# A change to a kernel

A Trainium2 kernel in raw Bass. Each change is traced through the code before it is run; then its result is given, and at the end why.

## The inputs

From the reference program:

~~~python
kernel_name = 'mk_perceiver_d1_seqx_r2_88ca54'
~~~

The reference program's inputs, by name, type and shape:

~~~text
x: float32 [8, 64, 512]
ctx_1024: float32 [8, 512, 512]
L0_xattn_w_cq: float32 [512]
L0_xattn_b_cq: float32 []
L0_xattn_w_c: float32 [512]
L0_xattn_b_c: float32 []
L0_xattn_w_q: float32 [512]
L0_xattn_b_q: float32 []
L0_xattn_W_l: float32 [512, 2048]
L0_xattn_b_l: float32 [512]
L0_attn_Wqkv_w: float32 [1536, 512]
L0_attn_Wqkv_b: float32 [1536]
L0_attn_conv_w: float32 [512, 512, 3]
L0_attn_conv_b: float32 [512]
L0_attn_out_w: float32 [512, 512]
L0_attn_out_b: float32 [512]
L0_ffn_gate_w: float32 [14, 512]
L0_ffn_w1: float32 [14, 512, 1024]
L0_ffn_b1: float32 [14, 1024]
L0_ffn_w2: float32 [14, 1024, 512]
L0_ffn_b2: float32 [14, 512]
~~~

## The kernel

This version passes the check below. Parts that the changes do not touch are left out, as marked.

~~~python
from contextlib import ExitStack
import concourse.bass as bass
from concourse import mybir
F32 = mybir.dt.float32
F32R = mybir.dt.float32r
I32 = mybir.dt.int32
U32 = mybir.dt.uint32
BF16 = mybir.dt.bfloat16
ALU = mybir.AluOpType
ACT = mybir.ActivationFunctionType
AX = mybir.AxisListType
P = 128
B, S = 8, 64
# ... lines 14 to 16 left out
N = B * S
NT = N // P
H, DH = 16, 32
HR = P // DH
E, F = 14, 1024
FT = F // P
MAX_BLOCKS = E + (2 * N - 1) // P + 1
OVER = MAX_BLOCKS - E
MORE = N // P - 1
ROW_BLOCKS = E + E * MORE + 1
# ... lines 27 to 35 left out
def perceiver_kernel(nc, t, out):
    ctx = ExitStack()
    with ctx:
# ... lines 39 to 48 left out
        ones = sb("ones", [P, E * MORE])
        ones_bf = sb("ones_bf", [P, P], BF16); before_bf = sb("before_bf", [P, P], BF16)
        before = sb("before", [P, P])
        expert_row_i = sb("expert_row_i", [P, E], I32); over_row_i = sb("over_row_i", [P, OVER], I32)
# ... lines 53 to 57 left out
        over_row = sb("over_row", [P, OVER])
# ... lines 59 to 71 left out
        w2, w2_lo = overlaid("w2", "w2_lo", [P, 2, FT * D])
# ... lines 73 to 95 left out
        A2, A2r = overlaid("A2", "A2r", [P, 3 * KT * N + KT * B * (S + 2)])
        zero_rows = A2[:, 7680:8192]
        cwT = A2[:, 0:2048].rearrange("p (k n) -> p k n", k=KT)
        c2qT, ccT, cqT = (A2[:, at:at + D].rearrange("p (k n) -> p k n", k=KT) for at in (2048, 2560, 3072))
# ... lines 100 to 111 left out
        conv_hi = (q_hi, k_hi, cn_hi)
        conv_lo = w1_lo[:, :, :].rearrange("p a (k n) -> p (a k) n", n=D)[:, KT:4 * KT, :]
        sco = w2[:, 1, 2048:4096].rearrange("p (u r k) -> p u r k", u=2, k=S)
        prb = A2[:, 2048:4096].rearrange("p (u r k) -> p u r k", u=2, k=S)
        prT = A2[:, 4096:6144].rearrange("p (u c n) -> p u c n", u=2, n=P)
        xg = A2[:, 0:1024].rearrange("p (u d) -> p u d", u=2)
        hpre = A2[:, 2048:3072]
        hT = A2[:, 3072:5120].rearrange("p (u f n) -> p u f n", u=2, f=FT)
        ysb = A2[:, 5120:6144].rearrange("p (u d) -> p u d", u=2)
        att_f, att_r = overlaid("att_f", "att_r", [P, 2 * Q])
        att = att_f[:, 0:Q]
        attT = att_f[:, Q:2 * Q].rearrange("p (k n) -> p k n", k=KT); c2q = sb("c2q", [P, D])
        slot_row_i = c2q[:, 0:P].bitcast(I32)
        over_e, over_r = (c2q[:, at:at + E * MORE] for at in (2 * P, 2 * P + P // 2))
        over_e_i, over_r_i = over_e.bitcast(I32), over_r.bitcast(I32)
        st = sb("st", [P, NT, 6]); mv = sb("mv", [P, NT, 2])
        sd = sb("sd", [P, NT]); rstd = sb("rstd", [P, NT])
        nmax = sb("nmax", [P, NT]); asum = sb("asum", [P, NT]); arec = sb("arec", [P, NT])
        msum = sb("msum", [P, NT])
        mT = sb("mT", [1, 2, S]); mmax = sb("mmax", [1, 2]); msb = sb("msb", [1, 2])
        batt = sb("batt", [P, NT, 2]); q2cT = sb("q2cT", [P, KT, B])
        hmax = sb("hmax", [P, H]); hsum = sb("hsum", [P, 2, H]); hrec = sb("hrec", [P, 2, H])
        lg = sb("lg", [P, NT, E]); lgc = sb("lgc", [P, NT, E]); lneg = sb("lneg", [P, NT]); top2 = sb("top2", [P, NT, 2])
        lsum = sb("lsum", [P, NT])
        top = sb("top", [P, NT, 8]); topi = sb("topi", [P, NT, 8], U32); topf = sb("topf", [P, NT, 2])
        wsum = sb("wsum", [P, NT]); wk = sb("wk", [P, NT, 2])
        oh = sb("oh", [P, 2, NT, E]); wsel = sb("wsel", [P, NT, E])
        wtmp = sb("wtmp", [P, NT, E]); wselT = sb("wselT", [ROWS3, NT, P], F32R)
        sel = sb("sel", [P, NT, E], BF16); sel_before = sb("sel_before", [P, NT, E], BF16)
        offset = sb("offset", [P, E]); beyond = sb("beyond", [P, E]); level = sb("level", [P, MORE])
        more = sb("more", [P, E, MORE]); made = sb("made", [P, E, MORE]); far = sb("far", [P, E])
        slot = sb("slot", [P, E])
        slot_c = sb("slot_c", [P, 2, E]); key = sb("key", [P, E, MORE]); base_slot = sb("base_slot", [P, 2])
        slot_k = sb("slot_k", [P, 2, NT]); slot_i = sb("slot_i", [P, 2, NT], I32)
        rank = sb("rank", [P, 2]); rel, inb, ww = (sb(v, [P, 2, 2, NT]) for v in ("rel", "inb", "ww")); lpos = sb("lpos", [P, 2, NT]); lw = sb("lw", [P, 2, NT]); wgot = sb("wgot", [P, 2, NT])
        G = 3 * FT // 4
        CH = G // 2
        c_hi_all = c_hi[:, :, :].rearrange("p k n -> p (k n)")
        w2_hi = [[A2r[:, 6144:7168], A2r[:, 7168:8192], wqkv_lo_flat[:, 4096:5120]],
                 [c_hi_all[:, 0:1024], c_hi_all[:, 1024:2048], wqkv_lo_flat[:, 5120:6144]]]
        h_hi = [v[:, 0:G * P].rearrange("p (f n) -> p f n", f=G) for v in (A2r[:, 1024:2048], att_r[:, :])]
        h_lo = A2r[:, 3072:5120].rearrange("p (u f n) -> p u f n", u=2, f=FT)[:, :, 0:G, :]
        c_hi_flat = c_hi[:, :, :].rearrange("p k n -> p (k n)")
        c_raw_flat = c_raw[:, :, :].rearrange("p k n -> p (k n)")
        ahead = [[wqkv_lo_flat[:, 0:F], wqkv_lo_flat[:, F:2 * F], A2r[:, 0:F], A2r[:, F:2 * F]],
                 [c_hi_flat[:, 0:F], c_hi_flat[:, F:2 * F],
                  w1_lo[:, 1, 2 * F:3 * F], w1_lo[:, 1, 3 * F:4 * F]]]
        ahead_raw = [[wqkv_flat[:, 0:F], wqkv_flat[:, F:2 * F], A2[:, 0:F], A2[:, F:2 * F]],
                     [c_raw_flat[:, 0:F], c_raw_flat[:, F:2 * F],
                      w1[:, 1, 2 * F:3 * F], w1[:, 1, 3 * F:4 * F]]]
        ahead_hi = [[wqkv_lo_flat[:, (2 + k) * F:(3 + k) * F] for k in range(KT)],
                    [w1_lo[:, 0, 0:F], w1_lo[:, 0, F:2 * F], w1_hi[:, 1, 2 * F:3 * F], w1_hi[:, 1, 3 * F:4 * F]]]
        wsel3 = att_f[:, 0:NT * ROWS3].rearrange("p (t e) -> p t e", t=NT)
        spread_rows = (attT[:, :, :], att[:, :].rearrange("p (t n) -> p t n", t=NT))
        slots_c = A2[:, 4096:4096 + 2 * (NT - 1) * E].rearrange("p (c t e) -> p c t e", c=2, t=NT - 1)
        bm, bv = (A2[:, at:at + OVER * E * MORE].rearrange("p (o i) -> p o i", o=OVER) for at in (4096, 4608))
        cnt = c2q[:, 3 * P:3 * P + NT * 2 * E].rearrange("p (t e) -> p t e", t=NT)
        blk_f = sb("blk_f", [P, 2, MAX_BLOCKS]); blk_i = sb("blk_i", [P, 2, MAX_BLOCKS], I32)
        steps = sb("steps", [P, 4])
        np_f = sb("np_f", [P, 4]); np_s = sb("np_s", [P, 2]); pairs_i = sb("pairs_i", [P, 2], I32)
        b1_sb = sb("b1_sb", [P, 2, FT])
        banks = ctx.enter_context(nc.psum_tensor("banks", [P, 8, 512], F32))
        pb = [banks[:, i, :] for i in range(8)]
        Z = pb[0:4]
        SC, TR, CQ, MI = pb[4:8]
        FB, PT, TB, PS, PO = pb[0:2], pb[2:4], pb[4], banks[:, 5:7, :], pb[7]
        LG = pb[6][:, 0:E]
        CNT = pb[5]
        HALF = (pb[4][:, 0:D // 2], pb[5][:, 0:D // 2])
        HP, HT, XT, YP = (pb[0:2], pb[2:4]), pb[4:6], pb[6], pb[7]
        XF = pb[2:4]
        x_in = [sem(f"x_in{n}") for n in range(NT)]
        qkv_high, qk_low, c_low = map(sem, ("qkv_high", "qk_low", "c_low"))
        wl_high, wl_low = sem("wl_high"), sem("wl_low")
        part_high = [sem(f"part_high{q}") for q in range(4)]; part_low = [sem(f"part_low{q}") for q in range(4)]
        conv_high, conv_low, pool_low, o_low = map(sem, ("conv_high", "conv_low", "pool_low", "o_low"))
        part_taken = sem("part_taken")
        q2c_taken, widths_in, score_params_in = sem("q2c_taken"), sem("widths_in"), sem("score_params_in")
        first_psum = sem("first_psum")
        wqkv_in, conv_in, wo_in, params_in = map(sem, ("wqkv_in", "conv_in", "wo_in", "params_in"))
        ctxT_in, ctxN_in = sem("ctxT_in"), sem("ctxN_in")
        wl_in = [sem(f"wl_in{i}") for i in range(4)]
        wl_first_in = [sem(f"wl_first_in{i}") for i in range(2)]
        w1_in, w2_in, b1_in = ([sem(f"{w}_in{u}") for u in range(2)] for w in ("w1", "w2", "b1"))
        consts, pool_step = sem("consts"), sem("pool_step")
        dve_step = sem("dve_step")
        normed, var_ready, root_ready = sem("normed"), sem("var_ready"), sem("root_ready")
        cT_psum, cT_ready, cw_ready = sem("cT_psum"), sem("cT_ready"), sem("cw_ready")
        s_psum, nmax_ready, exp_done, r_psum = map(sem, ("s_psum", "nmax_ready", "exp_done", "r_psum"))
        aT_psum, aT_ready, cq_psum, c2q_ready = map(sem, ("aT_psum", "aT_ready", "cq_psum", "c2q_ready"))
        c2qT_psum, c2qT_ready, cc_ready = map(sem, ("c2qT_psum", "c2qT_ready", "cc_ready"))
        m_ready, mT_psum, msub_ready, mexp_done = map(sem, ("m_ready", "mT_psum", "msub_ready", "mexp_done"))
        mn_ready, mn_psum, batt_ready, q2c_psum = map(sem, ("mn_ready", "mn_psum", "batt_ready", "q2c_psum"))
        cqT_ready, z_psum, pads_ready = sem("cqT_ready"), sem("z_psum"), sem("pads_ready")
        v_ready, fill_taken = sem("v_ready"), sem("fill_taken")
        filled = sem("filled")
        vx_in = [sem(f"vx_in{n}") for n in range(NT)]
        half_scored, sc_psum, sub_ready, pexp_done = map(sem, ("half_scored", "sc_psum", "sub_ready", "pexp_done"))
        hrec_ready, pr_ready, pT_psum, pT_ready = map(sem, ("hrec_ready", "pr_ready", "pT_psum", "pT_ready"))
        o_psum, o_ready, out_psum, out_taken = map(sem, ("o_psum", "o_ready", "out_psum", "out_taken"))
        lg_psum, lg_taken, lexp_done = map(sem, ("lg_psum", "lg_taken", "lexp_done"))
        top_ready = sem("top_ready")
        before_ready, last_psum, last_taken = sem("before_ready"), sem("last_psum"), sem("last_taken")
        count_taken = sem("count_taken")
        lastT_psum, last_ready, slot_row_made = sem("lastT_psum"), sem("last_ready"), sem("slot_row_made")
        sel_ready, count_psum, wsel_ready, wselT_psum = map(sem, ("sel_ready", "count_psum", "wsel_ready", "wselT_psum"))
        slots_ready, blocks_ready, scattered = map(sem, ("slots_ready", "blocks_ready", "scattered"))
        zero_made, rows_zeroed = sem("zero_made"), sem("rows_zeroed")
        gather_turn, spread_ready = sem("gather_turn"), sem("spread_ready")
        ahead_in = [sem(f"ahead_in{i}") for i in range(4)]
        next_in = [sem(f"next_in{u}") for u in range(2)]
# ... lines 223 to 270 left out
        def _(sp):
# ... lines 272 to 315 left out
            sp.dma_start(A2[:, 0:2 * F].rearrange("p (k f) -> p k f", k=2), first[0][:, 2:4]).then_inc(ahead_in[1], 16)
# ... lines 317 to 320 left out
            sp.dma_start(w2[:, 0, :].rearrange("p (k f) -> p k f", k=FT),
# ... lines 322 to 330 left out
            sp.dma_start(w2[:, 1, :].rearrange("p (k f) -> p k f", k=FT),
# ... lines 332 to 339 left out
            for u in range(2):
# ... lines 341 to 343 left out
                sp.dma_start(w2[:, u, :].rearrange("p (k f) -> p k f", k=FT),
# ... lines 345 to 349 left out
            def load_w2(b, u):
                e = expert_of(sp, b)
                sp.dma_start(w2[:, u, :].rearrange("p (k f) -> p k f", k=FT),
# ... lines 353 to 378 left out
        def _(act):
# ... lines 380 to 387 left out
            def copy_cT(l, n):
                act.wait_ge(cT_psum, NT * l + n + 1)
                nc.scalar.activation((c_hi if l == 1 else cT)[:, :, tile(n)], turn_bank(l, n)[:, :].rearrange(
                    "p (k n) -> p k n", k=KT), ACT.Copy).then_inc(cT_ready, 1)
            def widen_first():
                act.wait_ge(widths_in, 32)
                act.wait_ge(cT_ready, 1)
# ... lines 395 to 400 left out
            def high_part(part, n):
                if part == 0:
                    act.wait_ge(cT_ready, n + 1)
# ... lines 404 to 576 left out
            copy_prT(4)
            take(piece("conv", 1, 3))
            split_ahead(1, range(1))
            exponentials(6)
            copy_prT(5)
            copy_prT(6)
            copy_cT(2, 0)
            exponentials(7)
            root(1)
            copy_prT(7)
            copy_cT(2, 1)
            split_ahead(1, range(1, 2))
            root(2)
            copy_cT(2, 2)
            root(3)
            copy_cT(2, 3)
            act.wait_ge(o_psum, 4 * NT)
            split_ahead(1, range(2, KT))
            for n in range(NT):
                exp_logits(n)
            def gelu(b, u, loaded, first=False):
                act.wait_ge(hT_psum, b + 1)
                for f in range(FT):
                    if f == 0:
                        act.wait_ge(b1_in[u], loaded)
                    ins = nc.scalar.activation(hT[:, u, f, :], HT[f // 4][:, tile(f % 4)], ACT.Gelu,
                                               bias=b1_sb[:, u, f:f + 1])
                    if f == G - 1 and not first:
                        ins.then_inc(gelu_half, 1)
                ins.then_inc(gelu_done, 1)
                if not first:
                    act.wait_ge(gelu_half, b + 1)
                    nc.scalar.activation(h_hi[u], hT[:, u, 0:G, :], ACT.Copy).then_inc(h_high, 1)
            def high_w2(b, u, loaded):
                act.wait_ge(w2_in[u], loaded)
                for i in range(CH):
                    at = slice(2 * i * D, 2 * (i + 1) * D)
                    nc.scalar.activation(w2_hi[u][i], w2[:, u, at], ACT.Copy).then_inc(w2_high, 1)
            def store_first(b, u):
                act.wait_ge(y_taken, b + 2)
                act.dma_start(rows_dram[b * P:(b + 1) * P, :], ysb[:, u, :]).then_inc(y_free[u], 16)
            def store_y(b, u, turn=None):
                row = rows_of(act, b)
                if turn is not None:
                    act.wait_ge(y_psum, b + 3)
                    act.wait_ge(y_free[u], 16 * turn)
                    nc.scalar.activation(ysb[:, u, :], YP[:, :], ACT.Copy).then_inc(y_taken, 1)
                act.wait_ge(y_taken, b + 2)
                act.dma_start(rows_dram.rearrange("(b p) d -> b p d", p=P)[bass.ds(row, 1)]
                              .rearrange("o p d -> p (o d)"), ysb[:, u, :]).then_inc(y_free[u], 16)
            split_hi(0, next_in[0], 16, range(2, KT))
            gelu(0, 0, 16, True)
# ... lines 629 to 636 stand in the diff
            store_first(1, 1)
            high_w2(2, 0, 32)
            gelu(2, 0, 32)
            pairs = pair_count(act)
            with act.Fori(2, pairs) as i:
                for u in range(2):
                    split_hi(u, w1_in[u], 16 * i, range(KT))
                    if u == 0:
                        high_w2(2 * i - 1, 1, 16 * i)
                    else:
                        high_w2(2 * i, 0, 16 * i + 16)
                    store_y(2 * i - 2 + u, u, i)
                    if u == 0:
                        gelu(2 * i - 1, 1, 16 * i)
                    else:
                        gelu(2 * i, 0, 16 * i + 16)
            last = act.value_load(pairs_i[0:1, 1:2], min_val=E // 2 - 1, max_val=MAX_BLOCKS // 2 - 1)
            gelu(2 * last + 1, 1, 16 * last + 16, True)
            act.wait_ge(y_free[1], 16 * last + 16)
            for c in range(2):
                act.wait_ge(half_psum, c + 1)
                nc.scalar.activation(ysb[:, 1, c * D // 2:(c + 1) * D // 2], HALF[c], ACT.Copy).then_inc(half_taken, 1)
                if c == 0:
                    act.wait_ge(lastT_psum, 2)
                    nc.scalar.activation(last_wT[:, 1], XT[:, :].rearrange("p (t n) -> p t n", t=NT),
                                         ACT.Copy).then_inc(half_taken, 1)
        @block.gpsimd
        def _(pool):
            nc.gpsimd.memset(ident[:, :], 0.0).then_inc(pool_step, 1)
            nc.gpsimd.memset(before[:, :], 1.0).then_inc(pool_step, 1)
            nc.gpsimd.memset(causal[:, :], 0.0).then_inc(pool_step, 1)
            pool.wait_ge(pool_step, 3)
            nc.gpsimd.affine_select(out=ident[:, :], in_=ident[:, :], pattern=[[-1, P]], compare_op=ALU.not_equal,
                                    fill=1.0, base=0, channel_multiplier=1).then_inc(consts, 1)
            pool.wait_ge(consts, 1)
            nc.gpsimd.affine_select(out=before[:, :], in_=before[:, :], pattern=[[1, P]], compare_op=ALU.is_gt,
                                    fill=0.0, base=0, channel_multiplier=-1).then_inc(consts, 1)
            for j in range(2):
                pool.wait_ge(consts, 2 + j)
                v = causal[S * j:S * (j + 1), :]
                nc.gpsimd.affine_select(out=v, in_=v, pattern=[[-1, S]], compare_op=ALU.is_ge, fill=MASKED,
                                        base=0, channel_multiplier=1).then_inc(consts, 1)
            pool.wait_ge(consts, 4)
            nc.gpsimd.memset(ones[:, :], 1.0).then_inc(consts, 1)
            nc.gpsimd.memset(ones_bf[:, :], 1.0).then_inc(consts, 1)
            nc.gpsimd.memset(batt[:, :, :], 0.0).then_inc(consts, 1)
            nc.gpsimd.iota(expert_row_i[:, :], pattern=[[1, E]], base=0, channel_multiplier=0).then_inc(consts, 1)
            pool.wait_ge(consts, CONSTS - 1)
            nc.gpsimd.iota(over_row_i[:, :], pattern=[[1, OVER]], base=1, channel_multiplier=0).then_inc(consts, 1)
            nc.gpsimd.memset(zero_rows, 0.0).then_inc(zero_made, 1)
            nc.gpsimd.memset(b2_r[:, :].bitcast(F32), 0.0).then_inc(zero_made, 1)
            pool.wait_ge(s_psum, 1)
# ... lines 689 to 712 left out
            nc.gpsimd.iota(over_e_i, pattern=[[1, E], [0, MORE]], base=0, channel_multiplier=0).then_inc(slot_row_made, 1)
            nc.gpsimd.iota(over_r_i, pattern=[[-1, E * MORE]], base=E * MORE, channel_multiplier=0).then_inc(slot_row_made, 1)
# ... lines 715 to 751 left out
        def _(dve):
# ... lines 753 to 800 left out
            def widen(n):
                dve.wait_ge(cT_ready, n + 1)
# ... lines 803 to 870 left out
            def low_c(n):
                dve.wait_ge(cT_ready, NT + n + 1)
# ... lines 873 to 953 left out
            link(nc.vector.tensor_scalar(beyond[:, :], expert_row[:, :], float(P * (MORE - 1)), float(P * (E - 1)),
                                         ALU.mult, ALU.add))
            link(nc.vector.tensor_scalar(level[:, :], over_row[:, 0:MORE], float(P), None, ALU.mult))
# ... lines 957 to 976 left out
            def take_out(m):
                n = m % NT
                dve.wait_ge(o_psum, 2 * m + 2)
                for w in range(2):
# ... lines 981 to 986 left out
                    nc.vector.tensor_tensor(dst, src, bias, ALU.add).then_inc(o_ready, 1)
                if m >= NT:
                    return
                for w in range(2):
                    dve.wait_ge(o_ready, 2 * m + w + 1)
# ... lines 992 to 1046 left out
            def place(n):
                pos = cnt[:, n, 0:E]
                link(nc.vector.scalar_tensor_tensor(far[:, :], pos, float(P), beyond[:, :], ALU.is_ge, ALU.mult))
                link(nc.vector.tensor_tensor(slot[:, :], pos, offset[:, :], ALU.add))
                link(nc.vector.tensor_tensor(slot[:, :], slot[:, :], far[:, :], ALU.add))
                link(nc.vector.tensor_tensor(slot_c[:, :, :], oh[:, :, n, :],
                                             slot[:, :].unsqueeze(1).to_broadcast([P, 2, E]), ALU.mult))
                link(nc.vector.tensor_reduce(slot_k[:, :, n], slot_c[:, :, :], AX.X, ALU.add))
                nc.vector.tensor_copy(slot_i[:, :, n], slot_k[:, :, n]).then_inc(slots_ready, 1)
# ... lines 1056 to 1069 left out
            def list_blocks():
                upto = cnt[:, NT - 1, E:2 * E]
                link(nc.vector.tensor_tensor(more[:, :, :], upto.unsqueeze(2).to_broadcast([P, E, MORE]),
                                             level[:, :].unsqueeze(1).to_broadcast([P, E, MORE]), ALU.is_gt))
                flat = [v[:, :, :].rearrange("p e q -> p (e q)") for v in (made, more, key)] + [over_e, over_r]
                link(nc.vector.tensor_tensor_scan(flat[0], ones[:, :], flat[1], 0.0, ALU.mult, ALU.add))
                for c in range(4):
                    link(nc.vector.tensor_scalar(np_f[:, c:c + 1], made[:, E - 1, MORE - 1:MORE], 2.0 * c, None,
# ... lines 1078 to 1083 left out
                link(nc.vector.tensor_tensor(bm, over_row[:, :].unsqueeze(2).to_broadcast([P, OVER, E * MORE]),
                                             flat[2].unsqueeze(1).to_broadcast([P, OVER, E * MORE]), ALU.is_equal))
                for i in range(2):
                    link(nc.vector.tensor_tensor(bv, bm, flat[3 + i].unsqueeze(1).to_broadcast([P, OVER, E * MORE]),
                                                 ALU.mult))
                    link(nc.vector.tensor_reduce(blk_f[:, i, E:MAX_BLOCKS], bv, AX.X, ALU.add))
# ... lines 1090 to 1142 left out
            low_conv(0)
            low_conv(1)
            softmax(1)
            low_conv(2)
            sums(1)
            low_conv(3)
            dve.wait_ge(rows_zeroed, 16)
            take_out(0)
            low_conv(4)
            low_conv(5)
            softmax(2)
            sums(2)
            take_out(1)
            softmax(3)
            sums(3)
            for n in range(NT):
                add_out_bias(n)
            dve.wait_ge(slot_row_made, 3)
            link(nc.vector.tensor_copy(slot_row[:, :], slot_row_i))
            link(nc.vector.tensor_copy(over_e, over_e_i))
            link(nc.vector.tensor_copy(over_r, over_r_i))
            take_out(2)
            split_lo_ahead(0, range(2))
            take_out(3)
            softmax(4)
            split_lo_ahead(0, range(2, 3))
            sums(4)
            softmax(5)
            sums(5)
            take_out(4)
            softmax(6)
            split_lo_ahead(0, range(3, KT))
            sums(6)
            finish(0)
            take_out(5)
            norm(0)
            softmax(7)
            finish(1)
            take_out(6)
            sums(7)
            take_logits(0)
            variance(1)
            choose(0)
            after_choice(0)
            norm_by_root(1)
            finish(2)
            take_counts(0)
            variance(2)
            spread(0)
            take_out(7)
            take_logits(1)
# ... lines 1194 to 1204 stand in the diff
            spread(1)
            take_counts(2)
            spread(2)
            take_logits(3)
            choose(3)
            take_counts(3)
            spread(3)
            take_xT(0, 0)
            after_choice(3)
            place_rest()
            take_xT(1, 1)
            split_lo_ahead(1, range(1))
            split_lo_ahead(1, range(1, KT))
            def take_h(b, u):
                dve.wait_ge(h_psum, b + 1)
                if not isinstance(b, int) or b:
                    dve.wait_ge(hT_psum, b)
                for c in range(2):
                    nc.vector.tensor_copy(hpre[:, c * 512:(c + 1) * 512], HP[u][c][:, :]).then_inc(hpre_ready, 1)
            def routing_shares():
                dve.wait_ge(lexp_done, 2 * NT)
                link(nc.vector.reciprocal(lsum[:, :], lsum[:, :]))
                link(nc.vector.tensor_tensor(top2[:, :, :], top2[:, :, :], lsum[:, :].unsqueeze(2)
                                             .to_broadcast([P, NT, 2]), ALU.mult))
                link(nc.vector.tensor_reduce(wsum[:, :], top2[:, :, :], AX.X, ALU.add))
                link(nc.vector.tensor_scalar(wsum[:, :], wsum[:, :], 1e-10, None, ALU.max))
                link(nc.vector.reciprocal(wsum[:, :], wsum[:, :]))
                link(nc.vector.tensor_tensor(wk[:, :, :], top2[:, :, :], wsum[:, :].unsqueeze(2)
                                             .to_broadcast([P, NT, 2]), ALU.mult))
                link(nc.vector.tensor_tensor(wtmp[:, :, :], oh[:, 0], wk[:, :, 0:1].to_broadcast([P, NT, E]), ALU.mult))
                link(nc.vector.tensor_tensor(wsel[:, :, :], oh[:, 1], wk[:, :, 1:2].to_broadcast([P, NT, E]), ALU.mult))
                link(nc.vector.memset(wsel3, 0.0))
                for at in (0, 32, 64):
                    ins = nc.vector.tensor_tensor(wsel3[:, :, at:at + E], wsel[:, :, :], wtmp[:, :, :], ALU.add)
                    if at < 64:
                        link(ins)
                ins.then_inc(wsel_ready, 1)
            def low_w2(b, u):
                for i in range(CH):
                    dve.wait_ge(w2_high, CH * b + i + 1)
                    at = slice(2 * i * D, 2 * (i + 1) * D)
                    nc.vector.tensor_tensor(w2_lo[:, u, at], w2[:, u, at], w2_hi[u][i].bitcast(F32), ALU.subtract) \
                        .then_inc(w2_low, 1)
            def low_h(b, u):
                dve.wait_ge(h_high, b + 1)
                nc.vector.tensor_tensor(h_lo[:, u], hT[:, u, 0:G, :], h_hi[u].bitcast(F32), ALU.subtract) \
                    .then_inc(h_low, 1)
            def take_y(b, u, turn):
                dve.wait_ge(y_psum, b + 3)
                dve.wait_ge(y_free[u], 16 * turn)
                nc.vector.tensor_copy(ysb[:, u, :], YP[:, :]).then_inc(y_taken, 1)
# ... lines 1256 to 1317 left out
        def _(pe):
# ... lines 1319 to 1368 left out
            def attend(n):
# ... lines 1370 to 1373 left out
                else:
                    pe.wait_ge(cT_ready, 2)
# ... lines 1376 to 1428 left out
            def fill_conv(slot, g, bank, parts):
# ... lines 1430 to 1432 left out
                if 0 in parts:
                    pe.wait_ge(o_ready, 4 * n + 4)
# ... lines 1435 to 1451 left out
            def fill(*slot, parts=(0, 1)):
# ... lines 1453 to 1460 left out
                if what == "qk":
                    pe.wait_ge(cT_ready, NT + 2 * n + 2)
# ... lines 1463 to 1470 left out
                            mm(onto, wqkv_lo[:, k, tile(f)], c_hi[:, k, tokens], start=False, stop=False)
                        pe.wait_ge(c_low, 2 * n + 2)
                        for k in range(KT):
                            w_hi = qkv_hi[f // KT][:, k, tile(f % KT)]
                            ins = mm(onto, w_hi, c_lo[:, k, tokens], start=False, stop=(k == KT - 1))
                else:
                    pe.wait_ge(c_low, n + 1)
                    pe.wait_ge(qkv_high, 6)
                    for k in range(KT):
                        mm(bank[:, :], c_hi[:, k, tile(n)], v_hi[:, k, :], start=(k == 0), stop=False)
                        mm(bank[:, :], c_lo[:, k, tile(n)], v_hi[:, k, :], start=False, stop=False)
                    pe.wait_ge(pool_low, 2)
                    for k in range(KT):
                        ins = mm(bank[:, :], c_hi[:, k, tile(n)], wqkv_lo[:, k, 2 * D:3 * D], start=False,
                                 stop=(k == KT - 1))
                ins.then_inc(filled, 1)
            def scores(m, half):
                n = m % NT
                if half == 0:
                    if m:
                        pe.wait_ge(sub_ready, m)
                    if m >= NT:
                        last = ("conv", n // 2, KT - 1)
                    else:
                        last = BEFORE[-1] if n < 2 else ("qk", 1, 6)
                    pe.wait_ge(fill_taken, piece(*last) + 1)
                    for b in range(2):
                        mm(PS[:, b, :], ident_bf[:, :], causal_bf[:, :, :].rearrange("p h k -> p (h k)"),
                           start=True, stop=False, skip_group_check=True)
                else:
                    pe.wait_ge(half_scored, m + 1)
                for c in range(KT):
                    for b in range(2):
                        r = 2 * half + b
                        for j in range(2):
                            rows = slice(DH * r, DH * (r + 1))
                            cols = slice(n * P + S * j, n * P + S * (j + 1))
                            at = 2 * P * half + S * c
                            ins = mm(PS[S * j:S * (j + 1), b, at:at + S], qT[rows, c, cols],
                                     kT[rows, c, cols], start=False, stop=True, skip_group_check=True)
                ins.then_inc(sc_psum if half else half_scored, 1)
            def values(m):
                pe.wait_ge(pr_ready, m + 1)
                if m:
                    pe.wait_ge(pT_ready, 2 * m)
                for g in range(2 * HR):
                    ins = nc.tensor.transpose(PT[g // 4][:, tile(g % 4)],
                                              prb[:, m % 2, 2 * g:2 * g + 2, :].rearrange("p h k -> p (h k)"),
                                              ident[:, :])
                ins.then_inc(pT_psum, 1)
            def outputs(m):
# ... lines 1522 to 1528 stand in the diff
                if m < NT:
                    pe.wait_ge(vx_in[n], 32)
                for hp in range(2):
                    for j in range(2):
                        for r in range(HR):
                            for w in range(2):
                                h = HR * (2 * hp + w) + r
                                v = vN if w == j else vX
                                at = 2 * P * w + P * hp + S * j
                                ins = mm(out_bank(w)[DH * r:DH * (r + 1), at:at + S],
                                         v[S * w:S * (w + 1), n, DH * h:DH * (h + 1)],
                                         prT[S * w:S * (w + 1), u, 4 * (r % 2) + 2 * (r // 2) + hp, S * j:S * (j + 1)],
                                         start=True, stop=True)
                ins.then_inc(o_psum, 2)
            def out_project(n, half):
                g = len(FILLS) + n
                if half == 0:
                    if n >= 2:
                        pe.wait_ge(out_taken, n - 1)
                    else:
                        pe.wait_ge(fill_taken, g - 1)
                    pe.wait_ge(o_ready, 2 * (NT + n) + 2)
                    if n == 0:
                        pe.wait_ge(wo_in, 16)
                for k in range(half * KT // 2, (half + 1) * KT // 2):
                    ins = mm(FB[g % 2][:, :], cT[:, k, tile(n)], wo[:, k, :], start=(k == 0), stop=(k == KT - 1))
                if half:
                    ins.then_inc(out_psum, 1)
            def turn_gate(n):
# ... lines 1558 to 1564 stand in the diff
                pe.wait_ge(sub_ready, 2 * NT)
                if n:
                    pe.wait_ge(lg_taken, n)
                for k in range(KT):
                    ins = mm(LG, cT[:, k, tile(n)], gate[:, k, :], start=(k == 0), stop=(k == KT - 1))
                ins.then_inc(lg_psum, 1)
            def counts(n):
                pe.wait_ge(sel_ready, n + 1)
                pe.wait_ge(sub_ready, 2 * NT)
                if n:
                    pe.wait_ge(before_ready, n)
                    pe.wait_ge(count_taken, n)
                for i, own in enumerate((before_bf, ones_bf)):
                    at = i * E
                    if n:
                        mm(CNT[:, at:at + E], ones_bf[:, :], sel_before[:, n, :], start=True, stop=False)
                    ins = mm(CNT[:, at:at + E], own[:, :], sel[:, n, :], start=(n == 0), stop=True)
                ins.then_inc(count_psum, 1)
            fill(*BEFORE[0])
            project(NT - 1, 1)
            project(NT - 1, 3)
            turn_normed(1, NT - 2)
            project(NT - 1, 2).then_inc(z_psum, 1)
            fill(*BEFORE[1])
            fill(*BEFORE[2])
            fill(*BEFORE[3])
            turn_normed(1, NT - 1)
            fill("v", 0)
            scores(0, 0)
            fill("qk", 1, 0)
            scores(0, 1)
            fill("qk", 1, 2)
            scores(1, 0)
            fill("qk", 1, 4)
            scores(1, 1)
            fill("qk", 1, 6)
            values(0)
            fill("v", 1)
            outputs(0)
            scores(2, 0)
            fill("v", 2)
            scores(2, 1)
            values(1)
            fill("v", 3)
            outputs(1)
            scores(3, 0)
            scores(3, 1)
            fill("conv", 0, 0)
            values(2)
            fill("conv", 0, 1)
            outputs(2)
            fill("conv", 0, 2)
            values(3)
            fill("conv", 0, 3)
            outputs(3)
            def dispatch(n, e):
                pe.wait_ge(spread_ready, 2 * n + e + 1)
                if n == 0 and e == 0:
                    pe.wait_ge(pT_ready, 4 * NT)
                    for i in range(2):
                        mm(XF[i][:, :], zero_bf[:, :], causal_bf[:, :, :].rearrange("p h k -> p (h k)"),
                           start=True, stop=False, skip_group_check=True)
                for k in range(KT):
                    ins = mm(XF[e][:, tile(k)], cn[:, n, tile(k)], spread_rows[e][:, n, :],
                             start=False, stop=(n == NT - 1), skip_group_check=True)
                if n == NT - 1:
                    ins.then_inc(xT_psum, 1)
            scores(4, 0)
            fill("conv", 1, 0, parts=(0,))
            scores(4, 1)
            fill("conv", 1, 0, parts=(1,))
            fill("conv", 1, 1)
            scores(5, 0)
            fill("conv", 1, 2)
            scores(5, 1)
            values(4)
            fill("conv", 1, 3)
            outputs(4)
            scores(6, 0)
            scores(6, 1)
            values(5)
            out_project(0, 0)
            out_project(0, 1)
            outputs(5)
            scores(7, 0)
            out_project(1, 0)
            scores(7, 1)
            values(6)
            turn_gate(0)
            out_project(1, 1)
            outputs(6)
            gate_logits(0)
# ... lines 1657 to 1667 stand in the diff
            dispatch(0, 0)
# ... lines 1669 to 1676 stand in the diff
            dispatch(2, 0)
            dispatch(3, 0)
            dispatch(2, 1)
            dispatch(3, 1)
            def turn_x(b, u, loaded):
                pe.wait_ge(xg_in[u], loaded)
                pe.wait_ge(xT_ready, b)
                transposes(XT, xg[:, u, :]).then_inc(xT_psum, 1)
            def hidden(b, u, order=range(KT), done=0):
                pe.wait_ge(xT_ready, b + 1)
                if not isinstance(b, int) or b >= 2:
                    pe.wait_ge(hpre_ready, 2 * b - 2)
                first = isinstance(b, int) and b < 2
                for i, k in enumerate(order):
                    i += done
                    pe.wait_ge(lo_ready, KT * b + i + 1)
                    part = slice(k * F, (k + 1) * F)
                    high = ahead_hi[b][k] if first else w1_hi[:, u, part]
                    low = ahead[b][k] if first else w1_lo[:, u, part]
                    for c in range(2):
                        at = slice(c * 512, (c + 1) * 512)
                        mm(HP[u][c][:, :], xr[:, 0, u, k, :], high[:, at], start=(i == 0), stop=False)
                        mm(HP[u][c][:, :], xr[:, 0, u, k, :], low[:, at], start=False, stop=False)
                        ins = mm(HP[u][c][:, :], xr[:, 1, u, k, :], high[:, at], start=False,
                                 stop=(i == KT - 1))
                if done + len(order) == KT:
                    ins.then_inc(h_psum, 1)
                return ins
            def turn_hidden(b):
                pe.wait_ge(hpre_ready, 2 * b + 2)
                if not isinstance(b, int) or b:
                    pe.wait_ge(gelu_done, b)
                for f in range(FT):
                    ins = nc.tensor.transpose(HT[f // 4][:, tile(f % 4)], hpre[:, tile(f)], ident[:, :])
                ins.then_inc(hT_psum, 1)
            def output(b, u, loaded, between=None):
                pe.wait_ge(gelu_done, b + 1)
                pe.wait_ge(w2_in[u], loaded)
                if not isinstance(b, int) or b:
# ... lines 1716 to 1722 stand in the diff
                else:
                    ins = split_output(YP[:, :], b, u, 0, D, between)
                ins.then_inc(y_psum, 1)
            def split_output(onto, b, u, at, width, between=None):
                for f in range(G, FT):
                    mm(onto, hT[:, u, f, :], w2[:, u, f * D + at:f * D + at + width], start=(f == G), stop=False)
                if between:
                    between()
                pe.wait_ge(h_low, b + 1)
                for f in range(G):
                    if f % 2 == 0:
                        pe.wait_ge(w2_low, CH * b + f // 2 + 1)
                    cols = slice(f * D + at, f * D + at + width)
                    own = slice(f % 2 * D + at, f % 2 * D + at + width)
                    mm(onto, h_hi[u][:, f, :], w2_hi[u][f // 2][:, own], start=False, stop=False)
                    mm(onto, h_hi[u][:, f, :], w2_lo[:, u, cols], start=False, stop=False)
                    ins = mm(onto, h_lo[:, u, f, :], w2_hi[u][f // 2][:, own], start=False, stop=(f == G - 1))
                return ins
            def hidden_first():
                pe.wait_ge(xT_hi, 1)
                for k in range(KT):
                    pe.wait_ge(lo_ready, k + 1)
                    for c in range(2):
                        at = slice(c * 512, (c + 1) * 512)
                        mm(HP[0][c][:, :], xr[:, 0, 0, k, :], ahead_hi[0][k][:, at], start=(k == 0), stop=False)
                        mm(HP[0][c][:, :], xr[:, 0, 0, k, :], ahead[0][k][:, at], start=False, stop=False)
                pe.wait_ge(xT_ready, 1)
                for c in range(2):
                    for k in range(KT):
                        ins = mm(HP[0][c][:, :], xr[:, 1, 0, k, :], ahead_hi[0][k][:, c * 512:(c + 1) * 512],
                                 start=False, stop=(k == KT - 1))
                ins.then_inc(h_psum, 1)
            pe.sem_inc(y_psum, 2)
            hidden_first()
            pe.wait_ge(count_taken, NT)
            hidden(1, 1, range(2)).then_inc(part_taken, 1)
            turn_hidden(0)
            hidden(1, 1, range(2, KT), 2)
            output(0, 0, 16, lambda: turn_x(2, 0, 16))
            turn_hidden(1)
            hidden(2, 0, (2, 3, 0, 1))
            turn_x(3, 1, 16)
            output(1, 1, 16)
            turn_hidden(2)
            pe.wait_ge(wsel_ready, 1)
            pe.wait_ge(xT_ready, 4)
            for n in range(NT):
                ins = nc.tensor.transpose(XT[0:ROWS3, tile(n)], wsel3[:, n, :], ident[:, :])
            ins.then_inc(wselT_psum, 1)
            hidden(3, 1)
            pe.wait_ge(wselT_psum, 2)
# ... lines 1774 to 1794 left out
            for c in range(2):
                for f in range(FT):
                    at = f * D + c * D // 2
                    ins = mm(HALF[c], hT[:, 1, f, :], w2[:, 1, at:at + D // 2], start=(f == 0), stop=(f == FT - 1))
# ... lines 1799 to 1814 left out
def kernel(x, ctx_1024, L0_xattn_w_cq, L0_xattn_b_cq, L0_xattn_w_c, L0_xattn_b_c, L0_xattn_w_q, L0_xattn_b_q,
# ... lines 1816 to 1822 left out
    laid = {
# ... lines 1824 to 1835 left out
        "w1": L0_ffn_w1, "b1T": np.asarray(L0_ffn_b1).reshape(E, FT, P).transpose(0, 2, 1),
# ... lines 1837 to 1848 left out
~~~

## The check

Each version is built for the chip and then run in the instruction-level simulator with its race detector on. The run must end, and the outputs must be finite and agree with the reference within bounds. A version can fail by a data race, a semaphore race, a deadlock, NaN or inf, wrong values, a read of memory that it has not written, or a refusal by the build. The simulator fills memory that was never written with NaN and refuses most reads of bytes that still belong to an earlier tile.

## Change 1, to the kernel above

~~~diff
--- before.py
+++ after.py
@@ -629,8 +629,8 @@
             split_hi(0, w1_in[0], 16, range(2))
             split_hi(1, next_in[1], 16, range(2))
             act.wait_ge(scattered, 16 * 2 * NT)
+            gelu(1, 1, 16, True)
             store_first(0, 0)
-            gelu(1, 1, 16, True)
             for count, n in ((gelu_half, 2), (h_high, 2), (w2_high, 2 * CH)):
                 act.sem_inc(count, n)
             split_hi(1, w1_in[1], 16, range(2, KT))
@@ -1194,11 +1194,11 @@
             choose(1)
             norm_by_root(2)
             after_choice(1)
+            place(0)
             finish(3)
             variance(3)
             take_counts(1)
             norm_by_root(3)
-            place(0)
             take_logits(2)
             choose(2)
             after_choice(2)
@@ -1522,7 +1522,7 @@
                 n, u = m % NT, m % 2
                 pe.wait_ge(pT_ready, 2 * m + 2)
                 if m >= 2 * NT - 2:
-                    pe.wait_ge(cT_ready, m + 3)
+                    pe.wait_ge(cT_ready, 2 * NT + 1)
                 if m:
                     pe.wait_ge(o_ready, 2 * m)
                     pe.wait_ge(o_low, 4 * min(m, NT))
@@ -1558,7 +1558,7 @@
                 pe.wait_ge(normed, 2 * NT + n + 1)
                 if n:
                     pe.wait_ge(cT_ready, 2 * NT + n)
-                pe.wait_ge(o_ready, 2 * (NT + min(n + 2, NT)))
+                pe.wait_ge(o_ready, 2 * (NT + min(2 * n + 2, NT)))
                 transposes(TB, cn[:, n, :]).then_inc(cT_psum, 1)
             def gate_logits(n):
                 pe.wait_ge(cT_ready, 2 * NT + n + 1)
@@ -1657,11 +1657,11 @@
             out_project(2, 0)
             out_project(2, 1)
             values(7)
-            turn_gate(1)
             counts(0)
             outputs(7)
+            turn_gate(1)
+            out_project(3, 0)
             gate_logits(1)
-            out_project(3, 0)
             out_project(3, 1)
             turn_gate(2)
             counts(1)
@@ -1669,8 +1669,8 @@
             gate_logits(2)
             turn_gate(3)
             dispatch(0, 1)
+            gate_logits(3)
             counts(2)
-            gate_logits(3)
             dispatch(1, 0)
             dispatch(1, 1)
             counts(3)
@@ -1716,7 +1716,7 @@
                     pe.wait_ge(y_taken, b + 1)
                 if isinstance(b, int):
                     for f in range(FT):
-                        if between and f == FT // 2:
+                        if between and f == FT - 1:
                             between()
                         ins = mm(YP[:, :], hT[:, u, f, :], w2[:, u, f * D:(f + 1) * D],
                                  start=(f == 0), stop=(f == FT - 1))
~~~

### Trace

1. Hunks in order.
 - ACT: `gelu(1, 1, 16, True)` moves ahead of `store_first(0, 0)` (HT banks 4-5, hT, ysb, y_free[0]).
 - DVE: `place(0)` moves up to just after `after_choice(1)` (cnt, oh, far, slot, slot_k, slot_i, slots_ready).
 - PE `outputs`: the cT_ready wait becomes 2*NT+1 = 9 for m = 6 and 7.
 - PE `turn_gate`: the o_ready wait uses 2n+2 (bank 4).
 - PE order: `turn_gate(1)` after `outputs(7)`, and `out_project(3, 0)` before `gate_logits(1)`.
 - PE order: `gate_logits(3)` before `counts(2)` (banks 6, 5).
 - PE `output`: `between()` at f = 7 instead of 4 (banks 6, 7).

2. ACT hunk. Can gelu(1) need something that store_first(0, 0) provides? It waits `hT_psum` 2, from `turn_hidden(1)`. PE reaches that after `output(0, 0, 16, ...)`, which needs gelu_done 1, w2_in and, through turn_x(2), xg_in[0] 16 and xT_ready 2. turn_hidden(1) adds hpre_ready 4 and gelu_done 1. No printed line on that path waits y_free[0]. `take_y(b, u, turn)` waits `16 * turn`, and the store's own increment of y_free[0] first matters for the next use of ysb slot 0, block 2, whose output follows gelu(2), later on ACT than the store. The DVE call order in 1256 to 1317 is left out, but nothing printed closes a cycle. ysb is A2 5120:6144 and hT 3072:5120, so the later store overlaps no gelu write. The store still waits y_taken 2 and follows the scattered wait.

3. place(0). It reads cnt[:, 0] and oh[:, :, 0]. `take_counts(0)`, `choose(0)` and `after_choice(0)` still precede it, with spread(0), take_out(7) and choose(1) between. Bodies of take_counts and choose are left out. Its temporaries far, slot and slot_c are separate tensors, its steps go through link, and slot_i[:, :, 0] is its own column. slots_ready still rises first for n = 0, only earlier, and nothing in place waits on PE. No fault shows.

4. Bank 4 protocol. TB is `pb[4]`. The old waits indicate that outputs shares TB with turn_gate, though out_bank's definition is left out. The new PE order is turn_gate(0), outputs(6), outputs(7), turn_gate(1).
 - turn_gate(0): n = 0 gives 2*(4+2) = 12, after take_out(5), as before.
 - outputs(6): cT_ready 9, so copy_cT(2, 0) has read TB; o_ready 12.
 - outputs(7): o_ready 14 after take_out(6). cT_ready 9 suffices, since of the turn_gate calls only turn_gate(0) has written TB by then.
 - turn_gate(1): 2*(4+4) = 16, so both take_out(7) reads are complete; cT_ready 9.
 - turn_gate(2), (3): 16, with cT_ready 10 and 11.
 Every reader is ordered before the next writer. The old 2*(NT+n+2) would have given 14 at n = 1; the new formula supplies 16.

5. Does that order deadlock? take_out(7) on DVE comes after take_logits(0), variance(1), choose(0), norm_by_root(1), finish(2), take_counts(0) and spread(0). Those need gate_logits(0), out_project(2, 1) and counts(0), all before outputs(7) on PE. outputs(7) needs pT_ready 16 from copy_prT(7), which stands before copy_cT(2, 1) on ACT, behind root(1). root(1) needs variance(1), which is past only take_logits(0). So outputs(7) runs, take_out(7) runs, and turn_gate(1) has normed 10 and o_ready 16. The chain is acyclic.

6. out_project(3, 0) waits out_taken 2 and o_ready 2*(4+3)+2 = 16, both met. It accumulates in FB (bank 0 or 1) while gate_logits(1) opens bank 6. The Trainium skill's PSUM page puts the first_mm clear at one 2 KiB bank on the written quadrants, so neither group loses its bits. finish(3) needs out_project(3, 1) but comes after take_logits(1), which needs only gate_logits(1).

7. gate_logits(3) waits cT_ready 12 and lg_taken 3. turn_gate(3) precedes it; norm_by_root(3) needs take_counts(1) and counts(1), already issued. lg_taken 3 is take_logits(2), placed before spread(1) and take_counts(2). So it does not need counts(2), which then waits sel_ready 3, before_ready 2 and count_taken 2. Bank 6 and bank 5 are distinct and PS is free at sub_ready 8.

8. `between` at f == FT - 1 = 7 still runs once, before the last matmul. turn_x writes XT = bank 6 and YP is bank 7, so the YP group survives. Its wait xT_ready 2 does not depend on output(0)'s completion. It is only later in time.

9. Weighing: the riskiest new access is turn_gate(1) writing TB after outputs(7); `pe.wait_ge(o_ready, 2 * (NT + min(2 * n + 2, NT)))` closes it with 16, and cT_ready 9 matches the new order. The remaining moves keep their producers ahead. Remaining doubt is in the omitted helper bodies. A pass is forecast.

Verdict before the run: it passes the check (chance of passing: 87 in 100).

### Result

The version failed with a data race.

~~~text
RaceCondition: Single-core race (core 0)
WRITE(A2) without proper synchronization with prior op WRITE(A2) which is Activation instruction #163, but this WRITE is only synchronized with Activation instructions through #160.
Prior Instruction I-645 : ACT Activation wait:S[b1_in1]>=16 out=[dt.float32@A2_set+4096:[[8256, 128], [1, 128]]] in=[dt.float32@banks_set+2048:[[4096, 128], [1, 128]], dt.float32@b1_sb_set+8:[[16, 128], [1, 1]], 1, 0] func=ActivationFunctionType.Gelu 
Current Instruction I-1877 : DVE TensorTensor wait:S[dve_step]>=212 out=[dt.float32@A2_set+4096:[[8256, 128], [1, 336]]] in=[dt.float32@over_row_set:[[8, 128], [1, 8], [0, 42]], dt.float32@key_set:[[42, 128], [0, 8], [1, 42]]] op=AluOpType.is_equal  update:S[dve_step]++1
~~~

## Trying a fix

The DVE `is_equal` write of `bm` in `list_blocks`, A2 columns 4096 to 4431, is ordered only after Activation #160, while the prior write is Activation #163, the f = 0 step of `gelu(1, 1, 16, True)`. `hT[:, 1]` is A2 4096:5120, so it covers `bm` and also `bv` at 4608. Before the change `store_first(0, 0)` made ACT wait for y_taken 2 first; `take_y` on DVE likely supplies that count after `list_blocks`. Moving the store below the gelu removed this wait. hT_psum 2 needs only hpre_ready 4 and so does not cover the scratch. A repair must order the gelu after both scratch areas' last use. The y_taken wait in front of the gelu does this and keeps the store after it. No other printed move drops such a wait.

~~~diff
--- before.py
+++ after.py
@@ -630,4 +630,5 @@
             split_hi(1, next_in[1], 16, range(2))
             act.wait_ge(scattered, 16 * 2 * NT)
+            act.wait_ge(y_taken, 2)
             gelu(1, 1, 16, True)
             store_first(0, 0)
~~~

ACT again reaches the gelu only after y_taken 2, the same ordering as in the passing kernel. No cycle arises: block 0's output stands before `turn_hidden(1)` on PE and needs neither gelu(1) nor the store. The store's own wait is then already met, and its read of A2 5120:5632 is clear of hT. The left-out place of `list_blocks` and a hidden fault from the other moves are the remaining risks, and both look small. Chance of passing: 92 in 100.

The patched version passed the check.

The run confirms that `act.wait_ge(y_taken, 2)` closes the race; the patched version was not run on a chip. It rests on left-out lines, the calls on DVE of `list_blocks` and of `take_y` for block 0. It likely also waits for that `take_y` copy, which the scratch does not need, and the GELU no longer runs ahead of the `y_taken` wait: of the ACT hunk only the store's later place remains. The try's "needs only hpre_ready 4" is false: `turn_hidden(1)` also waits gelu_done 1 and follows `output(0, 0, ...)`. Its "must order" is too strong: `bm` and `bv` columns outside `hT` would also do.

## Why change 1 failed

The deciding rule is on the Trainium skill's overview page: engines run in parallel, and only semaphores order them. Before the change, the store's `act.wait_ge(y_taken, b + 2)` protected the shared words, by its place ahead of the GELU rather than by anything the store itself touches. On a chip `bm` or `bv` could overwrite GELU values, or GELU the scratch from which the block list is made.

The trace in hindsight. Step 2 went wrong. "ysb is A2 5120:6144 and hT 3072:5120, so the later store overlaps no gelu write" compares the GELU only with the store it swapped with. The step asked what the GELU needs, not which DVE accesses the store's y_taken wait had been holding it behind.

The printed aliases show the risk: `hT[:, 1]` begins at 4096, and so does `bm`. `list_blocks()` is defined but not called in the printed DVE calls down to the last `split_lo_ahead`, so its call likely stands later. The waits that stay ahead of the GELU's write (scattered, hT_psum and b1_in[1] among them) name nothing of the block list. That overlap had no printed line to close it, while step 9 named `turn_gate(1)` as the riskiest access.

Step 5's "past only take_logits(0)" is also short: `variance(1)` also follows `take_out(6)` and `sums(7)`. Its conclusion still holds, since `outputs(6)` and `scores(7, 1)` precede `outputs(7)` on PE and `exponentials(7)` precedes `root(1)` on ACT.

To carry over. When a read or a write moves ahead of a wait on its engine, list every view aliasing the range it touches and check which accesses by other engines or DMAs the wait had been ordering, not just those of the instruction swapped with it.
